# A change to a kernel

A Trainium2 kernel in raw Bass. Each change is traced through the code before it is run; then its result is given, and at the end why.

## The inputs

From the reference program:

~~~python
kernel_name = 'mk_audio_tower_d1_tok_audfeat1024_r4_648c46'
~~~

The reference program's inputs, by name, type and shape:

~~~text
x: float32 [8, 375, 128]
L0_tok_W: float32 [256, 640]
L0_tok_b: float32 [256]
L0_tok_gamma: float32 [256]
L0_tok_beta: float32 [256]
L0_tok_running_mean: float32 [256]
L0_tok_running_var: float32 [256]
L0_attn_attn_W: float32 [256, 768]
L0_attn_attn_b: float32 [768]
L0_attn_out_W: float32 [256, 256]
L0_attn_out_b: float32 [256]
L0_ffn_gate_w: float32 [16, 256]
L0_ffn_w1: float32 [16, 128, 256]
L0_ffn_w3: float32 [16, 128, 256]
L0_ffn_w2: float32 [16, 256, 128]
L0_ffn_sw1: float32 [128, 256]
L0_ffn_sw3: float32 [128, 256]
L0_ffn_sw2: float32 [256, 128]
~~~

## The kernel

This version passes the check below. Parts that the changes do not touch are left out, as marked.

~~~python
from contextlib import ExitStack
import numpy as np
import concourse.bass as bass
from concourse import mybir
B, T_IN, FEAT = 8, 375, 128
CONTEXT = 5
T = T_IN - (CONTEXT - 1)
D = 256
KC = D // 128
NT = -(-T // 128)
TP = NT * 128
ROWS = [min(128, T - 128 * t) for t in range(NT)]
H, HS = 16, 16
HH = H // 2
GROUPS = H // 4
PARTS = 3
# ... lines 17 to 20 left out
E, HID, TOPK = 16, 128, 4
N_WEIGHTS = 5
NE = E + 1
PICKS = TOPK + 1
C_EXPERT, C_WEIGHT, C_PLACE, C_OUTSIDE = D, D + PICKS, D + 2 * PICKS, D + 3 * PICKS
ROW = D + 3 * PICKS + 1
REGION = B * T + 128
MAX_TILES = (B * T * TOPK + E * 127) // 128
TILES_OF_ONE = -(-B * T // 128)
# ... lines 30 to 36 left out
VW = 32
F32 = mybir.dt.float32
BF16 = mybir.dt.bfloat16
U32 = mybir.dt.uint32
I32 = mybir.dt.int32
# ... lines 42 to 49 stand in the diff
             "rt": KC, "lg": 1, "rk": 1}
AHEAD = {"F": 2, "M": 1, "E": 0, "R": -1}
def stages(s):
    return {"F": s + 2 < B, "M": 0 <= s + 1 < B, "E": 0 <= s < B, "R": 0 <= s - 1 < B}
def work_plan():
    plan, held = {}, [None, None]
    for s in range(-2, B + 1):
        n = sum(stages(s)[stage] for _, _, stage in WORK) % 2
        for name, k, stage in WORK:
# ... lines 59 to 65 left out
for _s in range(1, B - 2):
    for _u in WORK:
        assert PLAN[_s, _u[0], _u[1]] == PLAN[1, _u[0], _u[1]]
def build(nc, xT_d, convw_d, vec_d, qkb_d, wqkv_d, wo_d, gate_d, w13_d, w2_d, out_d):
    with ExitStack() as ctx:
        def sb(name, shape, dt=F32):
            return ctx.enter_context(nc.sbuf_tensor(name, shape, dt))
# ... lines 73 to 77 left out
        expert_rows = nc.dram_tensor("expert_rows", (NE * REGION + 128, ROW), F32, kind="Internal").ap()
        results = nc.dram_tensor("results", (B * T * PICKS, D), F32, kind="Internal").ap()
# ... lines 80 to 84 left out
        qkb = sb("qkb", [128, 2, KC])
        wo = sb("wo", [128, KC, D])
        gate = sb("gate", [128, KC, E])
# ... lines 88 to 90 left out
        iota_e = sb("iota_e", [128, E])
# ... lines 92 to 94 left out
        resid = sb("resid", [128, B * NT, D])
        V = [sb(f"V{p}", [128, NT, H, VW]) for p in range(2)]
# ... lines 97 to 100 left out
        oT_raw = sb("oT_raw", [128, 2, TP])
        rden = sb("rden", [128, NT, 4])
        o = sb("o", [128, NT, D])
        oT = sb("oT", [128, KC, TP])
# ... lines 105 to 111 stand in the diff
        slot_no = sb("slot_no", [NE, SLOTS])
        tile_start = sb("tile_start", [NE, TILES_OF_ONE])
        up_to = sb("up_to", [NE, NE])
        ones_f = sb("ones_f", [NE, 128])
# ... lines 116 to 126 left out
        n2T = sb("n2T", [128, KC, TP])
        logit = sb("logit", [128, NT, E])
        top8 = sb("top8", [128, NT, 8])
        idx8 = sb("idx8", [128, NT, 8], U32)
        idxf = sb("idxf", [128, NT, TOPK])
        e4 = sb("e4", [128, NT, TOPK])
        esum = sb("esum", [128, NT])
        onehot = sb("onehot", [128, NT * TOPK, E])
        chosen = sb("chosen", [128, NT, E], BF16)
        position = sb("position", [128, NT, E])
        picked = sb("picked", [128, NT * TOPK, E])
        row_f = sb("row_f", [128, NT * TOPK])
        row_i = sb("row_i", [128, NT * TOPK], I32)
# ... lines 140 to 143 left out
        wqkv = sbe("wqkv", [128, KC, 3, D])
# ... lines 145 to 150 left out
        qkp = sbe("qkp", [128, 2, PARTS, KC, T], BF16)
        r1 = sbe("r1", [128, 2, T])
# ... lines 153 to 177 left out
        route_const, route_init = sem("route_const"), sem("route_init")
# ... lines 179 to 181 left out
        p2_done, parts_ready = sem("p2_done"), sem("parts_ready")
# ... lines 183 to 191 left out
        ln2_chain, rstd2_ready, n2_ready, shared_sent = sem("ln2_chain"), sem("rstd2_ready"), sem("n2_ready"), sem("shared_sent")
# ... lines 193 to 195 left out
        rt_chain, chosen_ready, margin_ready, e4_ready = sem("rt_chain"), sem("chosen_ready"), sem("margin_ready"), sem("e4_ready")
        position_ready, rows_sent, pad_const, pad_sent = sem("position_ready"), sem("rows_sent"), sem("pad_const"), sem("pad_sent")
# ... lines 198 to 207 left out
        evac = {name: sem(f"{name}_evacuated") for name in PER_BATCH}
        def wait(eng, s, value):
            if not isinstance(value, int) or value > 0:
                eng.wait_ge(s, value)
        def wait_apart(eng, s, value):
            wait(eng, s, value)
            if not isinstance(value, int):
                eng.sem_inc(waited, 1)
        def plan(s, name, k):
            return PLAN[s if isinstance(s, int) else 1, name, k]
        def steps(eng, step):
# ... lines 219 to 228 stand in the diff
        def octets(eng, octet):
            octet(0, DEEP, True, False)
            with eng.Fori(1, OCTETS - 1) as q:
                octet(q, DEEP, False, False)
# ... lines 233 to 235 left out
        def _(sp):
# ... lines 237 to 239 left out
            def step(s, p, F, M, X, R):
                f, m = s + 2, s + 1
                if F:
                    wait_apart(sp, conv_ready, NT * f)
                    sp.dma_start(xT[:], xT_d[bass.ds(f, 1)].rearrange("a p t -> (a p) t")).then_inc(x_in, 16)
                for half in range(2):
                    if M:
                        wait_apart(sp, evac["mt"], 2 * m + half + 1)
                        for i in range(PARTS):
                            sp.dma_start(Qs[1 - p][SROWS + i:SROWS + i + 1, half * HH:(half + 1) * HH, 0:T],
                                         nmT[i * HH:(i + 1) * HH, 0:T]).then_inc(nmax_in[half], 16)
                    if F:
                        wait_apart(sp, parts_ready, 4 * f + 2 * half + 2)
                        wait_apart(sp, stack_in[half], 16 * 12 * f)
                        sp.dma_start(qk_scratch[half].rearrange("q a p t -> p q a t"),
                                     qkp[:, :, :, half, :]).then_inc(qk_stored[half], 16)
                        if X:
                            wait_apart(sp, ex_ready, H * s + (half + 1) * HH)
                        wait_apart(sp, qk_stored[half], 16 * (f + 1))
                        for qk, (stack, part) in enumerate(((Qs, Q_PART), (Ks, K_PART))):
                            for c in range(len(part)):
                                sp.dma_start(stack[p][HS * c:HS * (c + 1), half * HH:(half + 1) * HH, 0:T],
                                             qk_scratch[half, qk, part[c]].rearrange("(h d) t -> d h t", d=HS)
                                             ).then_inc(stack_in[half], 16)
                if X and not M:
                    sp.wait_ge(v_mm_ready, NT * B)
                    sp.wait_ge(parts_ready, 4 * B)
                    sp.wait_ge(resid_ready, NT * B)
                    for half in range(2):
                        sp.wait_ge(qk_stored[half], 16 * B)
                    sp.wait_ge(n2_ready, NT * (B - 1))
                    for c in range(KC):
                        sp.dma_start(w13[:, c], w13_d[:, c]).then_inc(w_in, 16)
                    sp.wait_ge(ex_ready, H * (B - 1))
                    sp.dma_start(w2[:], w2_d).then_inc(w_in, 16)
# ... lines 275 to 283 stand in the diff
            slot_regs = [sp.alloc_register(f"row{u}") for u in range(DEEP)]
            region_regs = [sp.alloc_register(f"region{e}") for e in range(E)]
            sp.wait_ge(shared_sent, 16 * NT * B)
            sp.wait_ge(pad_sent, 16 * 2)
            sp.wait_ge(pv_ready, GROUPS * B)
            sp.wait_ge(masked, H * B)
            def load_slot(q, u, row, first):
# ... lines 291 to 294 left out
                sp.dma_start(rows[:, u, :], expert_rows[bass.ds(row, 128)]).then_inc(rows_in[u], 16)
            def octet(q, n):
                sp.load(slot_regs[0:n], slot_row_i[0:1, bass.ds(DEEP * q, n)])
# ... lines 298 to 303 left out
            for e in range(E):
                row = sp.snap(region_regs[e], min_val=0, max_val=NE * REGION)
                sp.dma_start(expert_rows[bass.ds(row, 128)], padding[:]).then_inc(pad_sent, 16)
# ... lines 307 to 310 left out
            sp.wait_ge(pad_sent, 16 * (E + 2))
            sp.wait_ge(rows_sent, 16 * NT * TOPK * B)
            with sp.Fori(SHARED_OCTETS, OCTETS - 1) as q:
# ... lines 314 to 317 left out
            def load(b, t):
                sp.dma_start(yc[0:ROWS[t], t, :], results[bass.ds(PICKS * (T * b + 128 * t), PICKS * ROWS[t])]
                             .rearrange("(p k) d -> p (k d)", k=PICKS)).then_inc(yc_in[t], 16)
            def store(b, t):
                wait_apart(sp, total_ready, NT * b + t + 1)
                sp.dma_start(out_d[bass.ds(T * b + 128 * t, ROWS[t])], total[0:ROWS[t], t, :]).then_inc(out_sent[t], 16)
# ... lines 324 to 331 left out
            for t in range(NT):
                sp.wait_ge(out_sent[t], 16 * B)
        @block.tensor
        def _(pe):
# ... lines 336 to 340 left out
            def step(s, p, F, M, X, R):
                f, m = s + 2, s + 1
                def bank(name, k):
                    b, was = plan(s, name, k)
                    if was is not None:
                        wait(pe, evac[was[0]], PER_BATCH[was[0]] * (s + was[2]) + was[1] + 1)
                    return work[:, b, :]
                def maxima_scores(h):
# ... lines 349 to 351 left out
                    wait(pe, mxa_done, H * m + h)
# ... lines 353 to 355 left out
                    wait(pe, mxb_done, H * m + h)
# ... lines 357 to 369 left out
                def weigh_values(g):
                    pe.wait_ge(masked, H * s + 4 * g + 4)
                    if g == 0:
                        pe.wait_ge(evac["v"], NT * (s + 1))
                    for kt in range(NT):
                        for j in range(4):
# ... lines 376 to 379 left out
                            mm = pe.matmul(pv[32 * j:32 * j + VW, g % 2, q0:T], V[p][:, kt, h, :], probs,
                                           start=(kt == 0), stop=(kt == NT - 1))
                    mm.then_inc(pv_ready, 1)
                def transpose_raw(g):
                    w = bank("onorm", g)
                    pe.wait_ge(raw_ready, GROUPS * s + g + 1)
                    for t in range(NT):
                        mm = pe.transpose(w[:, 128 * t:128 * (t + 1)], oT_raw[:, g % 2, 128 * t:128 * (t + 1)], ident[:])
                    mm.then_inc(rawt_ready, 1)
                def conv(t):
# ... lines 390 to 392 left out
                    for c in range(CONTEXT):
                        mm = pe.matmul(w[0:ROWS[t], 0:D], xT[:, 128 * t + c:128 * t + c + ROWS[t]], convw[:, c, :],
                                       start=(c == 0), stop=(c == CONTEXT - 1))
                    mm.then_inc(conv_ready, 1)
                def transpose_n1(t):
                    w = bank("n1t", t)
                    pe.wait_ge(n1_ready, NT * f + t + 1)
                    for c in range(KC):
                        mm = pe.transpose(w[:, 128 * c:128 * c + ROWS[t]], n1[0:ROWS[t], t, 128 * c:128 * (c + 1)],
                                          ident[0:ROWS[t], 0:ROWS[t]])
                    mm.then_inc(n1t_ready, 1)
                def project_qk(u):
                    w = bank("qk", u)
                    half, qk = u // 2, u % 2
                    if u == 0:
                        pe.wait_ge(evac["n1t"], NT * (f + 1))
                    for c in range(KC):
                        mm = pe.matmul(w[:, 0:T], wqkv[:, c, qk, 128 * half:128 * (half + 1)], n1T[:, c, 0:T],
                                       start=(c == 0), stop=(c == KC - 1))
                    mm.then_inc(qk_ready, 1)
                def project_v(t):
                    w = bank("v", t)
                    for c in range(KC):
                        mm = pe.matmul(w[0:ROWS[t], 0:D], n1T[:, c, 128 * t:128 * t + ROWS[t]], wqkv[:, c, 2, :],
                                       start=(c == 0), stop=(c == KC - 1))
                    mm.then_inc(v_mm_ready, 1)
                def transpose_maxima(half):
                    w = bank("mt", half)
                    pe.wait_ge(nm_chain, 8 * m + 4 * half + 4)
                    for t in range(NT):
                        mm = pe.transpose(w.bitcast(BF16)[0:PARTS * HH, 128 * t:128 * (t + 1)],
                                          nm_parts[:, t, :, :].rearrange("p a h -> p (a h)"), ident_bf[:])
                    mm.then_inc(nmt_ready, 1)
                def transpose_o(c):
                    w = bank("ot", c)
                    if c == 0:
                        pe.wait_ge(evac["onorm"], GROUPS * (s + 1))
                    for t in range(NT):
                        mm = pe.transpose(w[:, 128 * t:128 * (t + 1)], o[:, t, 128 * c:128 * (c + 1)], ident[:])
                    mm.then_inc(ott_ready, 1)
                def project_out(t):
                    w = bank("out", t)
                    if t == 0:
                        pe.wait_ge(evac["ot"], KC * (s + 1))
                    for c in range(KC):
                        mm = pe.matmul(w[0:ROWS[t], 0:D], oT[:, c, 128 * t:128 * t + ROWS[t]], wo[:, c, :],
                                       start=(c == 0), stop=(c == KC - 1))
                    mm.then_inc(out_ready, 1)
                def transpose_n2(c):
# ... lines 442 to 448 stand in the diff
                    w = bank("lg", 0)
                    pe.wait_ge(evac["rt"], KC * s)
                    for t in range(NT):
                        for c in range(KC):
                            mm = pe.matmul(w[:, E * t:E * (t + 1)], n2T[:, c, 128 * t:128 * (t + 1)], gate[:, c, :],
                                           start=(c == 0), stop=(c == KC - 1))
                    mm.then_inc(logits_ready, 1)
                def ranks():
                    w = bank("rk", 0)
                    pe.wait_ge(chosen_ready, s)
                    for t in range(NT + 1):
                        for before in range(min(t, NT - 1) + 1):
                            rows_before = tri_bf if before == t else ones_bf
                            last = before == min(t, NT - 1)
                            mm = pe.matmul(w[:, E * t:E * (t + 1)], rows_before[0:ROWS[before], :],
                                           chosen[0:ROWS[before], before, :], start=(before == 0), stop=last)
                    mm.then_inc(ranks_ready, 1)
                for h in range(H):
                    if M:
# ... lines 468 to 481 stand in the diff
                        transpose_maxima(0)
                    if X and h == 9:
                        transpose_raw(1)
                    if F and h in (10, 11):
                        project_qk(h - 10)
                    if R and h == 12:
# ... lines 488 to 492 left out
                    if F and h == 14:
                        project_qk(2)
                if F:
# ... lines 496 to 499 left out
                if F:
# ... lines 501 to 504 left out
                if M:
# ... lines 506 to 509 left out
                if F:
                    project_v(1)
                    project_v(2)
            steps(pe, step)
            pe.wait_ge(evac["rk"], B)
            pe.wait_ge(mxb_done, H * B)
            pe.transpose(mx[0:NE, 0, 0:128], next_row[:], ident[:]).then_inc(rows_no_ready, 1)
            pe.wait_ge(tb_chain, 3)
            pe.wait_ge(exp_done, H * B)
            pe.matmul(ex[0:NE, 0, 0:1], up_to[:], tiles[:], start=True, stop=True).then_inc(last_ready, 1)
            pe.wait_ge(tb_chain, 6)
            pe.wait_ge(raw_ready, GROUPS * B)
# ... lines 522 to 526 left out
            def transpose_rows(q, u):
                j = DEEP * q + u
                pe.wait_ge(rows_in[u], 16 * (q + 1))
                wait(pe, rowT_copied, j - 1)
                for c in range(KC):
                    mm = pe.transpose(work[:, u % 2, 128 * c:128 * (c + 1)], rows[:, u, 128 * c:128 * (c + 1)], ident[:])
                mm.then_inc(rowt_ready, 1)
            def hidden_units(j, u, e):
                pe.wait_ge(rowT_copied, j + 1)
                wait(pe, hidden_ready, j - 1)
                for c in range(KC):
                    mm = pe.matmul(ex[:, u % 2, 0:2 * HID], rowsT[:, u % 2, 128 * c:128 * (c + 1)],
                                   w13[:, c, bass.ds(e, 1), :].rearrange("p a h -> p (a h)"), start=(c == 0), stop=(c == KC - 1))
                mm.then_inc(hid_ready, 1)
            def transpose_hidden(j, u):
                pe.wait_ge(hidden_ready, j + 1)
                wait(pe, hiddenT_copied, j - 1)
                pe.transpose(mx[:, u % 2, 0:128], hidden[:, u % 2, :], ident[:]).then_inc(hiddent_ready, 1)
            def expert_out(j, u, e):
                pe.wait_ge(hiddenT_copied, j + 1)
                wait(pe, y_scaled, j - 1)
# ... lines 548 to 568 left out
        def _(act):
            act.wait_ge(prep, 1)
            def step(s, p, F, M, X, R):
# ... lines 572 to 579 left out
                def copy_raw(g):
                    act.wait_ge(pv_ready, GROUPS * s + g + 1)
                    nc.scalar.activation(oT_raw[:, g % 2, 0:T], pv[:, g % 2, 0:T], ACT.Copy).then_inc(raw_ready, 1)
                def copy_n1T(t):
                    act.wait_ge(n1t_ready, NT * f + t + 1)
                    w = bank("n1t", t).rearrange("p (c n) -> p c n", n=128)
                    nc.scalar.activation(n1T[:, :, 128 * t:128 * t + ROWS[t]], w[:, 0:KC, 0:ROWS[t]],
                                         ACT.Copy).then_inc(evac["n1t"], 1)
                def first_part(u):
                    half, qk = u // 2, u % 2
                    act.wait_ge(qk_ready, 4 * f + u + 1)
# ... lines 591 to 596 stand in the diff
                    nc.scalar.activation(nmT[:, 0:T], bank("mt", half).bitcast(BF16)[0:PARTS * HH, 0:T],
                                         ACT.Copy).then_inc(evac["mt"], 1)
                def copy_oT(c):
                    act.wait_ge(ott_ready, KC * s + c + 1)
                    nc.scalar.activation(oT[:, c, :], bank("ot", c)[:, 0:TP], ACT.Copy).then_inc(evac["ot"], 1)
                def copy_n2T(c):
                    act.wait_ge(n2t_ready, KC * (s - 1) + c + 1)
                    nc.scalar.activation(n2T[:, c, 0:T], bank("rt", c)[:, 0:T], ACT.Copy).then_inc(evac["rt"], 1)
                def choice_exponentials():
                    act.wait_ge(margin_ready, s)
                    nc.scalar.activation(e4[:], e4[:], ACT.Exp).then_inc(e4_ready, 1)
# ... lines 608 to 616 stand in the diff
                    if M and h == 9:
# ... lines 618 to 629 stand in the diff
                    copy_oT(1)
                if M:
                    copy_maxima(1)
            steps(act, step)
            act.wait_ge(table_ready, 2)
            def copy_rowsT(j, u):
                act.wait_ge(rowt_ready, j + 1)
                wait(act, hid_ready, j - 1)
                nc.scalar.activation(rowsT[:, u % 2, :], work[:, u % 2, 0:D], ACT.Copy).then_inc(rowT_copied, 1)
            def octet(q, n, first, last):
                for u in range(n):
# ... lines 641 to 644 left out
                    wait(act, hidden_ready, j - 1)
# ... lines 646 to 649 left out
        def _(dve):
# ... lines 651 to 657 left out
            for p in range(2):
                nc.vector.memset(V[p][:, :, :, HS:HS + 1], 1.0)
                nc.vector.memset(Ks[p][SROWS:XROWS, :, :], 1.0)
            dve.wait_ge(const_in, 16 * N_WEIGHTS)
# ... lines 662 to 668 stand in the diff
            nc.vector.tensor_tensor(bn_shift[:], mean, bn_scale[:], ALU.mult).then_inc(dve_const, 1)
            dve.wait_ge(dve_const, 5)
            nc.vector.tensor_tensor(bn_shift[:], beta, bn_shift[:], ALU.subtract).then_inc(dve_const, 1)
            def step(s, p, F, M, X, R):
# ... lines 673 to 681 left out
                def conv_evac(t):
                    n = NT * f + t
                    dve.wait_ge(conv_ready, n + 1)
                    nc.vector.tensor_tensor(u1[0:ROWS[t], t % 2, :], bank("conv", t)[0:ROWS[t], 0:D], conv_b[0:ROWS[t]],
                                            ALU.add).then_inc(evac["conv"], 1)
                    dve.wait_ge(evac["conv"], n + 1)
                    wait(dve, h_ready, n - 1)
                    nc.vector.scalar_tensor_tensor(out=u2[0:ROWS[t], t % 2, :], in0=u1[0:ROWS[t], t % 2, :], scalar=0.0,
                                                   in1=bn_scale[0:ROWS[t]], op0=ALU.max, op1=ALU.mult).then_inc(bn_ready, 1)
                def ln1_stats(t):
                    n = NT * f + t
                    wait_apart(dve, h_ready, n + 1)
                    nc.vector.bn_stats(stats[0:ROWS[t], t, :], hcur[0:ROWS[t], t, :]).then_inc(ln_chain, 1)
                    wait_apart(dve, ln_chain, 3 * n + 1)
                    nc.vector.bn_aggr(mv[0:ROWS[t], t, :], stats[0:ROWS[t], t, :]).then_inc(ln_chain, 1)
                    dve.wait_ge(ln_chain, 3 * n + 2)
                    nc.vector.tensor_scalar(mv[0:ROWS[t], t, 1:2], mv[0:ROWS[t], t, 1:2], EPS, None, ALU.add).then_inc(ln_chain, 1)
                def ln1_norm(t):
                    n = NT * f + t
                    dve.wait_ge(rstd_ready, n + 1)
                    nc.vector.tensor_scalar(n1[0:ROWS[t], t, :], hcur[0:ROWS[t], t, :], mv[0:ROWS[t], t, 0:1],
                                            rstd[0:ROWS[t], t:t + 1], ALU.subtract, ALU.mult).then_inc(n1_ready, 1)
                def residue(u):
                    half, qk = u // 2, u % 2
                    dve.wait_ge(p1_ready, 4 * f + u + 1)
                    wait(dve, parts_ready, 4 * f + u - 1)
                    nc.vector.scalar_tensor_tensor(out=r1[:, u % 2, :], in0=bank("qk", u)[:, 0:T], scalar=qkb[:, qk, half:half + 1],
                                                   in1=qkp[:, qk, 0, half, :], op0=ALU.add, op1=ALU.subtract
                                                   ).then_inc(evac["qk"], 1)
                def values(t):
# ... lines 712 to 715 left out
                    nc.vector.tensor_tensor(V[p][0:r, t, :, 0:HS], bank("v", t)[0:r, 0:D].rearrange("p (h d) -> p h d", h=H),
                                            v_b[0:r].rearrange("p (h d) -> p h d", h=H), ALU.add).then_inc(evac["v"], 1)
                def split_maxima(half):
                    n = 8 * m + 4 * half
                    src = nmax[:, :, half * HH:(half + 1) * HH]
                    dve.wait_ge(mxa_done, H * m + (half + 1) * HH)
                    dve.wait_ge(mxb_done, H * m + (half + 1) * HH)
                    wait(dve, nmt_ready, 2 * m + half)
# ... lines 724 to 730 left out
                def normalise(g):
                    dve.wait_ge(rawt_ready, GROUPS * s + g + 1)
                    if g:
                        dve.wait_ge(evac["onorm"], GROUPS * s + g)
                    w = bank("onorm", g)[:, 0:TP].rearrange("p (t j e) -> p t j e", t=NT, j=4)
                    nc.vector.reciprocal(rden[:], w[:, :, :, HS]).then_inc(rden_ready, 1)
                    dve.wait_ge(rden_ready, GROUPS * s + g + 1)
                    for t in range(NT):
                        last = nc.vector.tensor_tensor(
                            o[:, t, 64 * g:64 * (g + 1)].rearrange("p (j d) -> p j d", j=4), w[:, t, :, 0:HS],
                            rden[:, t, :].unsqueeze(2).to_broadcast([128, 4, HS]), ALU.mult)
                    last.then_inc(evac["onorm"], 1)
                def residual(t):
                    r, n = ROWS[t], NT * s + t
                    row = resid[0:r, bass.ds(n, 1), :].rearrange("p a d -> p (a d)")
                    dve.wait_ge(out_ready, n + 1)
                    nc.vector.tensor_tensor(row, bank("out", t)[0:r, 0:D], row, ALU.add).then_inc(evac["out"], 1)
                    wait_apart(dve, evac["out"], n + 1)
                    nc.vector.bn_stats(stats2[0:r, t, :], row).then_inc(ln2_chain, 1)
                    wait_apart(dve, ln2_chain, 3 * n + 1)
                    nc.vector.bn_aggr(mv2[0:r, t, :], stats2[0:r, t, :]).then_inc(ln2_chain, 1)
                    dve.wait_ge(ln2_chain, 3 * n + 2)
                    nc.vector.tensor_scalar(mv2[0:r, t, 1:2], mv2[0:r, t, 1:2], EPS, None, ALU.add).then_inc(ln2_chain, 1)
# ... lines 754 to 769 stand in the diff
                def route_top():
                    wait_apart(dve, evac["lg"], s)
                    for t in range(NT):
                        last = nc.vector.max(top8[:, t, :], logit[:, t, :])
                    last.then_inc(rt_chain, 1)
                def route_index():
                    wait_apart(dve, rt_chain, ROUTE_OPS * (s - 1) + 2)
                    for t in range(NT):
                        last = nc.vector.max_index(idx8[:, t, :], top8[:, t, :], logit[:, t, :])
                    last.then_inc(rt_chain, 1)
                    nc.vector.tensor_tensor(e4[:], top8[:, :, 0:TOPK], top8[:, :, 0:1].to_broadcast([128, NT, TOPK]),
                                            ALU.subtract).then_inc(margin_ready, 1)
# ... lines 782 to 788 stand in the diff
                                            ALU.is_equal).then_inc(rt_chain, 1)
                def route_chosen():
                    after(6)
                    nc.vector.tensor_reduce(position[:], onehot[:].rearrange("p (t k) e -> p t e k", k=TOPK),
                                            AX.X, ALU.add).then_inc(rt_chain, 1)
                    after(7)
                    nc.vector.tensor_copy(chosen[:], position[:]).then_inc(chosen_ready, 1)
                def route_weights():
                    dve.wait_ge(e4_ready, s)
                    nc.vector.tensor_reduce(esum[:], e4[:], AX.X, ALU.add).then_inc(rt_chain, 1)
# ... lines 799 to 805 stand in the diff
                    dve.wait_ge(ranks_ready, s)
                    dve.wait_ge(chosen_ready, s)
                    nc.vector.tensor_tensor(position[:], w[:, 0:NT * E].rearrange("p (t e) -> p t e", t=NT),
                                            next_row[:, 1:NE].unsqueeze(1).to_broadcast([128, NT, E]), ALU.add).then_inc(rt_chain, 1)
                    after(11)
                    nc.vector.tensor_tensor(next_row[:, 1:NE], next_row[:, 1:NE], w[:, NT * E:(NT + 1) * E],
                                            ALU.add).then_inc(evac["rk"], 1)
                    nc.vector.tensor_tensor(picked[:].rearrange("p (t k) e -> p t k e", k=TOPK),
                                            onehot[:].rearrange("p (t k) e -> p t k e", k=TOPK),
                                            position[:].unsqueeze(2).to_broadcast([128, NT, TOPK, E]), ALU.mult).then_inc(rt_chain, 1)
# ... lines 816 to 823 stand in the diff
                        maxima(h)
                    if R and h in ROUTE:
                        ROUTE[h]()
                    if F and 2 <= h < 5:
                        conv_evac(h - 2)
                    if F and 3 <= h < 6:
                        ln1_stats(h - 3)
                    if F and 4 <= h < 7:
# ... lines 832 to 834 left out
                    if M and h == 8:
# ... lines 836 to 838 left out
                    if F and h in (10, 11):
# ... lines 840 to 842 left out
                    if F and h == 14:
                        residue(2)
                if F:
                    residue(3)
                if M:
# ... lines 848 to 850 left out
                if F:
# ... lines 852 to 855 left out
                if F:
# ... lines 857 to 870 left out
            nc.vector.tensor_scalar(step_row[:], tiles[:].to_broadcast([NE, 128]), -128.0, float(REGION), ALU.mult, ALU.add).then_inc(tb_chain, 1)
# ... lines 872 to 878 left out
            nc.vector.tensor_scalar(slot_expert_i[:, 2:SLOTS + 2], pv[0:1, 0, 0:SLOTS], float(NE - 1), None, ALU.min).then_inc(table_ready, 1)
# ... lines 880 to 882 left out
            nc.vector.tensor_scalar(slot_row_i[:], slot_row[:], float(NE * REGION), None, ALU.min).then_inc(table_ready, 1)
            def copy_hiddenT(j, u):
                dve.wait_ge(hiddent_ready, j + 1)
                wait(dve, y_ready, j - 1)
                nc.vector.tensor_copy(hiddenT[:, u % 2, :], mx[:, u % 2, 0:128]).then_inc(hiddenT_copied, 1)
            def gated(j, u):
                dve.wait_ge(silu_ready, j + 1)
                wait(dve, hiddent_ready, j - 1)
                nc.vector.tensor_tensor(hidden[:, u % 2, :], silu[:, u % 2, :], ex[:, u % 2, HID:2 * HID],
                                        ALU.mult).then_inc(hidden_ready, 1)
            def places(q, u, first):
                j = DEEP * q + u
                dve.wait_ge(rows_in[u], 16 * (q + 1))
                wait(dve, place_chain, 2 * j)
# ... lines 897 to 926 left out
            def combine(b, t, first):
                r, n = ROWS[t], NT * b + t
# ... lines 929 to 937 left out
            with dve.Fori(1, B) as b:
# ... lines 939 to 941 left out
        def _(pool):
# ... lines 943 to 945 left out
            nc.gpsimd.affine_select(out=ident[:], in_=ident[:], pattern=[[-1, 128]], compare_op=ALU.not_equal, fill=1.0,
                                    base=0, channel_multiplier=1).then_inc(pool_const, 1)
            nc.gpsimd.affine_select(out=mask_bf[:], in_=mask_bf[:], pattern=[[0, 2], [-1, 128]], compare_op=ALU.is_ge,
                                    fill=NEG, base=0, channel_multiplier=1).then_inc(pool_const, 1)
            nc.gpsimd.iota(iota_e[:], pattern=[[1, E]], base=0, channel_multiplier=0,
                           allow_small_or_imprecise_dtypes=True).then_inc(pool_const, 1)
            nc.gpsimd.memset(tri_bf[:], 1.0).then_inc(route_const, 1)
            nc.gpsimd.memset(ones_bf[:], 1.0).then_inc(route_const, 1)
            pool.wait_ge(route_const, 1)
            nc.gpsimd.affine_select(out=tri_bf[:], in_=tri_bf[:], pattern=[[1, 128]], compare_op=ALU.is_gt,
                                    fill=0.0, base=0, channel_multiplier=-1).then_inc(route_const, 1)
            nc.gpsimd.memset(padding[:], 0.0).then_inc(pad_const, 1)
# ... lines 958 to 976 stand in the diff
            nc.gpsimd.memset(neg_half[:], -0.5).then_inc(pool_const, 1)
            nc.gpsimd.tensor_scalar(bn_shift[:], var, EPS, None, ALU.add).then_inc(pool_const, 1)
            pool.wait_ge(pool_const, 7)
            nc.gpsimd.tensor_tensor(bn_scale[:], bn_shift[:], neg_half[:], ALU.pow).then_inc(pool_const, 1)
            pool.wait_ge(dve_const, 6)
            def step(s, p, F, M, X, R):
                f = s + 2
                def mask(h):
                    wait_apart(pool, exp_done, H * s + h + 1)
                    blocks = P[:, h % 8, :, 0:128]
                    nc.gpsimd.affine_select(out=blocks, in_=blocks, pattern=[[0, 2], [1, 128]], compare_op=ALU.is_ge,
                                            fill=0.0, base=0, channel_multiplier=-1)
                    block = P[:, h % 8, 1, T - 128:T]
                    nc.gpsimd.affine_select(out=block, in_=block, pattern=[[1, 128]], compare_op=ALU.is_ge,
                                            fill=0.0, base=0, channel_multiplier=-1).then_inc(masked, 1)
                def shift(t):
                    r, n = ROWS[t], NT * f + t
# ... lines 994 to 996 left out
                    nc.gpsimd.tensor_tensor(resid[0:r, bass.ds(n, 1), :].rearrange("p a d -> p (a d)"), hcur[0:r, t, :],
                                            out_b[0:r], ALU.add).then_inc(resid_ready, 1)
                def inverse_deviation(t, chain, moments, out, n, ready):
                    pool.wait_ge(chain, 3 * n + 3)
                    nc.gpsimd.tensor_tensor(out[0:ROWS[t], t:t + 1], moments[0:ROWS[t], t, 1:2], neg_half[0:ROWS[t], 0:1],
# ... lines 1002 to 1009 stand in the diff
                for h in range(H):
                    if X:
                        mask(h)
                    if F and 2 <= h < 5:
# ... lines 1014 to 1036 stand in the diff
                    wait_apart(pool, y_scaled, DEEP * q + u + 1)
                    nc.gpsimd.indirect_dma_start(
                        out=results, out_offset=bass.IndirectOffsetOnAxis(ap=place_i[:, u:u + 1], axis=0),
                        in_=scaled[:, u, :], in_offset=None, bounds_check=B * T * PICKS - 1, oob_is_err=False
                    ).then_inc(result_sent[u], 16)
            octets(pool, octet)
            def shared(b, t, first):
                r, n = ROWS[t], NT * b + t
# ... lines 1045 to 1047 left out
                nc.gpsimd.tensor_tensor(total[0:r, t, :], yc[0:r, t, TOPK * D:PICKS * D],
                                        resid[0:r, bass.ds(n, 1), :].rearrange("p a d -> p (a d)"), ALU.add).then_inc(shared_ready, 1)
            for t in range(NT):
                shared(0, t, True)
            with pool.Fori(1, B) as b:
                for t in range(NT):
                    shared(b, t, False)
def kernel(x, L0_tok_W, L0_tok_b, L0_tok_gamma, L0_tok_beta, L0_tok_running_mean, L0_tok_running_var,
# ... lines 1056 to 1064 left out
    arrays = {
# ... lines 1066 to 1069 left out
        "qkb": qkv_b[:, 0:2, :].transpose(1, 0, 2).reshape(2, KC, 128).transpose(2, 0, 1),
        "wqkv": qkv_w.transpose(0, 2, 1, 3).reshape(KC, 128, 3, D).transpose(1, 0, 2, 3),
# ... lines 1072 to 1083 left out
~~~

## The check

Each version is built for the chip and then run in the instruction-level simulator with its race detector on. The run must end, and the outputs must be finite and agree with the reference within bounds. A version can fail by a data race, a semaphore race, a deadlock, NaN or inf, wrong values, a read of memory that it has not written, or a refusal by the build. The simulator fills memory that was never written with NaN and refuses most reads of bytes that still belong to an earlier tile.

## Change 1, to the kernel above

~~~diff
--- before.py
+++ after.py
@@ -42,8 +42,8 @@
 ALU = mybir.AluOpType
 ACT = mybir.ActivationFunctionType
 AX = mybir.AxisListType
-WORK = ([("rt", 0, "R"), ("rt", 1, "R"), ("conv", 0, "F"), ("conv", 1, "F"), ("lg", 0, "R"), ("conv", 2, "F"), ("onorm", 0, "E")] + [("n1t", t, "F") for t in range(NT)]
-        + [("mt", 0, "M"), ("onorm", 1, "E"), ("qk", 0, "F"), ("qk", 1, "F"), ("rk", 0, "R"), ("onorm", 2, "E"), ("qk", 2, "F"),
+WORK = ([("conv", 0, "F"), ("rt", 0, "R"), ("conv", 1, "F"), ("rt", 1, "R"), ("conv", 2, "F"), ("onorm", 0, "E"), ("lg", 0, "R")]
+        + [("n1t", t, "F") for t in range(NT)] + [("mt", 0, "M"), ("onorm", 1, "E"), ("qk", 0, "F"), ("qk", 1, "F"), ("rk", 0, "R"), ("onorm", 2, "E"), ("qk", 2, "F"),
            ("qk", 3, "F"), ("onorm", 3, "E"), ("v", 0, "F"), ("ot", 0, "E"), ("ot", 1, "E"), ("mt", 1, "M")]
         + [("out", t, "E") for t in range(NT)] + [("v", 1, "F"), ("v", 2, "F")])
 PER_BATCH = {"conv": NT, "n1t": NT, "qk": 4, "v": NT, "onorm": GROUPS, "ot": KC, "mt": 2, "out": NT,
@@ -105,7 +105,7 @@
         stats2 = sb("stats2", [128, NT, 6])
         mv2 = sb("mv2", [128, NT, 2])
         rstd2 = sb("rstd2", [128, NT])
-        n2 = sb("n2", [128, NT, ROW])
+        n2s = [sb(f"n2_{p}", [128, NT, ROW]) for p in range(2)]
         tri_bf = sb("tri_bf", [128, 128], BF16)
         ones_bf = sb("ones_bf", [128, 128], BF16)
         padding = sb("padding", [128, ROW])
@@ -219,10 +219,10 @@
             step(-2, 0, True, False, False, False)
             step(-1, 1, True, True, False, False)
             step(0, 0, True, True, True, False)
-            with eng.Fori(0, (B - 4) // 2) as pair:
+            step(1, 1, True, True, True, True)
+            with eng.Fori(1, (B - 2) // 2) as pair:
+                step(2 * pair, 0, True, True, True, True)
                 step(2 * pair + 1, 1, True, True, True, True)
-                step(2 * pair + 2, 0, True, True, True, True)
-            step(B - 3, 1, True, True, True, True)
             step(B - 2, 0, False, True, True, True)
             step(B - 1, 1, False, False, True, True)
             step(B, 0, False, False, False, True)
@@ -275,9 +275,9 @@
                 if R:
                     wait_apart(sp, position_ready, s)
                     for t in range(NT):
-                        sp.dma_start(expert_rows[bass.ds(T * (s - 1) + 128 * t, ROWS[t])], n2[0:ROWS[t], t, :]
+                        sp.dma_start(expert_rows[bass.ds(T * (s - 1) + 128 * t, ROWS[t])], n2s[1 - p][0:ROWS[t], t, :]
                                      ).then_inc(shared_sent, 16)
-            sp.wait_ge(pad_const, 4)
+            sp.wait_ge(pad_const, 5)
             for row in (B * T, NE * REGION):
                 sp.dma_start(expert_rows[row:row + 128], padding[:]).then_inc(pad_sent, 16)
             steps(sp, step)
@@ -442,7 +442,7 @@
                     w = bank("rt", c)
                     pe.wait_ge(n2_ready, NT * s)
                     for t in range(NT):
-                        mm = pe.transpose(w[:, 128 * t:128 * t + ROWS[t]], n2[0:ROWS[t], t, 128 * c:128 * (c + 1)],
+                        mm = pe.transpose(w[:, 128 * t:128 * t + ROWS[t]], n2s[1 - p][0:ROWS[t], t, 128 * c:128 * (c + 1)],
                                           ident[0:ROWS[t], 0:ROWS[t]])
                     mm.then_inc(n2t_ready, 1)
                 def gate_logits():
@@ -468,14 +468,14 @@
                         maxima_scores(h)
                     if X:
                         exp_scores(h)
-                    if R and h < KC:
-                        transpose_n2(h)
                     if F and 2 <= h < 5:
                         conv(h - 2)
-                    if R and h == 3:
-                        gate_logits()
+                    if R and 2 <= h < 2 + KC:
+                        transpose_n2(h - 2)
                     if X and h == 5:
                         transpose_raw(0)
+                    if R and h == 5:
+                        gate_logits()
                     if F and 6 <= h < 9:
                         transpose_n1(h - 6)
                     if M and h == 9:
@@ -591,6 +591,10 @@
                     wait(act, qk_stored[half], 16 * f)
                     nc.scalar.activation(qkp[:, qk, 0, half, :], bank("qk", u)[:, 0:T], ACT.Identity,
                                          bias=qkb[:, qk, half:half + 1]).then_inc(p1_ready, 1)
+                def second_part(u):
+                    half, qk = u // 2, u % 2
+                    act.wait_ge(evac["qk"], 4 * f + u + 1)
+                    nc.scalar.activation(qkp[:, qk, 1, half, :], r1[:, u % 2, :], ACT.Copy).then_inc(p2_done, 1)
                 def copy_maxima(half):
                     act.wait_ge(nmt_ready, 2 * m + half + 1)
                     wait(act, nmax_in[1 - half], 16 * PARTS * (m + half))
@@ -608,9 +612,9 @@
                 for h in range(H):
                     if X:
                         exponentials(h)
-                    if R and h < KC:
-                        copy_n2T(h)
-                    if R and h == 8:
+                    if R and 2 <= h < 2 + KC:
+                        copy_n2T(h - 2)
+                    if R and h == 9:
                         choice_exponentials()
                     if F and 6 <= h < 9:
                         copy_n1T(h - 6)
@@ -618,12 +622,16 @@
                         copy_maxima(0)
                     if F and h in (10, 11):
                         first_part(h - 10)
+                    if F and h in (11, 12):
+                        second_part(h - 11)
                     if X and h in (4, 8, 12):
                         copy_raw(h // 4 - 1)
                     if F and h == 14:
                         first_part(2)
                 if F:
                     first_part(3)
+                    second_part(2)
+                    second_part(3)
                 if X:
                     copy_raw(3)
                     copy_oT(0)
@@ -662,7 +670,7 @@
             nc.vector.tensor_scalar(wqkv[:, :, 0, :], wqkv[:, :, 0, :], HS ** -0.5, None, ALU.mult)
             nc.vector.tensor_scalar(qkb[:, 0, :], qkb[:, 0, :], HS ** -0.5, None, ALU.mult).then_inc(prep, 1)
             dve.wait_ge(pool_const, 8)
-            dve.wait_ge(route_init, 12)
+            dve.wait_ge(route_init, 15)
             nc.vector.tensor_copy(ident_bf[:], ident[:]).then_inc(dve_const, 1)
             nc.vector.tensor_tensor(bn_scale[:], gamma, bn_scale[:], ALU.mult).then_inc(dve_const, 1)
             dve.wait_ge(dve_const, 4)
@@ -754,16 +762,13 @@
                 def ln2_norm(t):
                     r, n = ROWS[t], NT * s + t
                     dve.wait_ge(rstd2_ready, n + 1)
-                    if t == 0:
-                        wait(dve, rows_sent, 16 * NT * TOPK * s)
-                        wait(dve, shared_sent, 16 * NT * s)
-                    nc.vector.tensor_scalar(n2[0:r, t, 0:D], resid[0:r, bass.ds(n, 1), :].rearrange("p a d -> p (a d)"),
+                    nc.vector.tensor_scalar(n2s[p][0:r, t, 0:D], resid[0:r, bass.ds(n, 1), :].rearrange("p a d -> p (a d)"),
                                             mv2[0:r, t, 0:1], rstd2[0:r, t:t + 1],
                                             ALU.subtract, ALU.mult).then_inc(n2_ready, 1)
                 def after(k):
                     dve.wait_ge(rt_chain, ROUTE_OPS * (s - 1) + k)
                 def route_logits():
-                    nc.vector.tensor_scalar(n2[:, :, C_PLACE:C_PLACE + PICKS], n2[:, :, C_PLACE:C_PLACE + PICKS], float(PICKS * T), None,
+                    nc.vector.tensor_scalar(n2s[1 - p][:, :, C_PLACE:C_PLACE + PICKS], n2s[1 - p][:, :, C_PLACE:C_PLACE + PICKS], float(2 * PICKS * T), None,
                                             ALU.add).then_inc(rt_chain, 1)
                     dve.wait_ge(logits_ready, s)
                     nc.vector.tensor_copy(logit[:].rearrange("p t e -> p (t e)"), bank("lg", 0)[:, 0:NT * E]).then_inc(evac["lg"], 1)
@@ -782,7 +787,7 @@
                 def route_onehot():
                     after(3)
                     nc.vector.tensor_copy(idxf[:], idx8[:, :, 0:TOPK]).then_inc(rt_chain, 1)
-                    nc.vector.tensor_copy(n2[:, :, C_EXPERT:C_EXPERT + TOPK], idx8[:, :, 0:TOPK]).then_inc(rt_chain, 1)
+                    nc.vector.tensor_copy(n2s[1 - p][:, :, C_EXPERT:C_EXPERT + TOPK], idx8[:, :, 0:TOPK]).then_inc(rt_chain, 1)
                     after(5)
                     nc.vector.tensor_tensor(onehot[:], iota_e[:].unsqueeze(1).to_broadcast([128, NT * TOPK, E]),
                                             idxf[:].rearrange("p t k -> p (t k)").unsqueeze(2).to_broadcast([128, NT * TOPK, E]),
@@ -799,7 +804,7 @@
                     after(8)
                     nc.vector.reciprocal(esum[:], esum[:]).then_inc(rt_chain, 1)
                     after(9)
-                    nc.vector.tensor_tensor(n2[:, :, C_WEIGHT:C_WEIGHT + TOPK], e4[:], esum[:].unsqueeze(2).to_broadcast([128, NT, TOPK]),
+                    nc.vector.tensor_tensor(n2s[1 - p][:, :, C_WEIGHT:C_WEIGHT + TOPK], e4[:], esum[:].unsqueeze(2).to_broadcast([128, NT, TOPK]),
                                             ALU.mult).then_inc(rt_chain, 1)
                 def route_positions():
                     w = bank("rk", 0)
@@ -816,8 +821,10 @@
                     after(12)
                     nc.vector.tensor_reduce(row_f[:], picked[:], AX.X, ALU.add).then_inc(rt_chain, 1)
                     after(13)
+                    wait(dve, rows_sent, 16 * NT * TOPK * (s - 1))
+                    wait(dve, shared_sent, 16 * NT * (s - 1))
                     nc.vector.tensor_copy(row_i[:], row_f[:]).then_inc(position_ready, 1)
-                ROUTE = {4: route_logits, 5: route_top, 6: route_index, 7: route_onehot, 8: route_chosen, 10: route_weights,
+                ROUTE = {6: route_logits, 7: route_top, 8: route_index, 9: route_onehot, 10: route_chosen, 11: route_weights,
                          13: route_positions}
                 for h in range(H):
                     if M:
@@ -958,19 +965,21 @@
             pool.wait_ge(pad_const, 1)
             nc.gpsimd.memset(padding[:, C_EXPERT:C_EXPERT + PICKS], -2.0).then_inc(pad_const, 1)
             nc.gpsimd.memset(padding[:, C_OUTSIDE:C_OUTSIDE + 1], float(B * T * PICKS)).then_inc(pad_const, 1)
-            nc.gpsimd.memset(n2[:], 0.0).then_inc(pad_const, 1)
-            pool.wait_ge(pad_const, 4)
-            nc.gpsimd.memset(n2[:, :, C_EXPERT + TOPK:C_EXPERT + PICKS], -1.0).then_inc(route_init, 1)
-            nc.gpsimd.memset(n2[:, :, C_WEIGHT + TOPK:C_WEIGHT + PICKS], 1.0).then_inc(route_init, 1)
-            nc.gpsimd.iota(n2[:, :, C_PLACE:C_PLACE + PICKS], pattern=[[PICKS * 128, NT], [1, PICKS]], base=-PICKS * T,
-                           channel_multiplier=PICKS, allow_small_or_imprecise_dtypes=True).then_inc(route_init, 1)
+            nc.gpsimd.memset(n2s[0][:], 0.0).then_inc(pad_const, 1)
+            nc.gpsimd.memset(n2s[1][:], 0.0).then_inc(pad_const, 1)
+            pool.wait_ge(pad_const, 5)
+            for p, n2 in enumerate(n2s):
+                nc.gpsimd.memset(n2[:, :, C_EXPERT + TOPK:C_EXPERT + PICKS], -1.0).then_inc(route_init, 1)
+                nc.gpsimd.memset(n2[:, :, C_WEIGHT + TOPK:C_WEIGHT + PICKS], 1.0).then_inc(route_init, 1)
+                nc.gpsimd.iota(n2[:, :, C_PLACE:C_PLACE + PICKS], pattern=[[PICKS * 128, NT], [1, PICKS]], base=PICKS * T * (p - 2),
+                               channel_multiplier=PICKS, allow_small_or_imprecise_dtypes=True).then_inc(route_init, 1)
             for dst, pattern, per_partition in (
                     (slot_no[:], [[1, SLOTS]], 0), (slot_offset[:], [[128, SLOTS]], 0), (tile_start[:], [[128, TILES_OF_ONE]], 0),
                     (region_start[:], [[0, 1]], REGION), (next_row[:], [[REGION, NE]], 0), (up_to[:], [[1, NE]], -1)):
                 nc.gpsimd.iota(dst, pattern=pattern, base=0, channel_multiplier=per_partition,
                                allow_small_or_imprecise_dtypes=True).then_inc(route_init, 1)
             nc.gpsimd.memset(ones_f[:], 1.0).then_inc(route_init, 1)
-            pool.wait_ge(route_init, 10)
+            pool.wait_ge(route_init, 13)
             nc.gpsimd.tensor_scalar(up_to[:], up_to[:], 0.0, None, ALU.is_ge).then_inc(route_init, 1)
             nc.gpsimd.memset(next_row[:, 0:1], float(B * T)).then_inc(route_init, 1)
             pool.wait_ge(vec_in, 16)
@@ -1002,8 +1011,6 @@
                                             ALU.pow).then_inc(ready, 1)
                 def parts(u):
                     half, qk, n = u // 2, u % 2, 4 * f + u
-                    wait_apart(pool, evac["qk"], n + 1)
-                    nc.gpsimd.tensor_copy(qkp[:, qk, 1, half, :], r1[:, u % 2, :]).then_inc(p2_done, 1)
                     pool.wait_ge(p2_done, n + 1)
                     nc.gpsimd.tensor_tensor(qkp[:, qk, 2, half, :], r1[:, u % 2, :], qkp[:, qk, 1, half, :],
                                             ALU.subtract).then_inc(parts_ready, 1)
@@ -1014,23 +1021,26 @@
                         shift(h - 2)
                     if F and 3 <= h < 6:
                         inverse_deviation(h - 3, ln_chain, mv, rstd, NT * f + h - 3, rstd_ready)
-                    if F and h in (10, 11):
-                        parts(h - 10)
-                    if F and h == 14:
-                        parts(2)
+                    if F and h in (11, 12):
+                        parts(h - 11)
                 if F:
+                    parts(2)
                     parts(3)
+                def send(t):
+                    for k in range(TOPK):
+                        n = TOPK * t + k
+                        nc.gpsimd.indirect_dma_start(
+                            out=expert_rows, out_offset=bass.IndirectOffsetOnAxis(ap=row_i[0:ROWS[t], n:n + 1], axis=0),
+                            in_=n2s[1 - p][0:ROWS[t], t, :], in_offset=None).then_inc(rows_sent, 16)
                 if R:
                     wait_apart(pool, position_ready, s)
-                    for t in range(NT):
-                        for k in range(TOPK):
-                            n = TOPK * t + k
-                            nc.gpsimd.indirect_dma_start(
-                                out=expert_rows, out_offset=bass.IndirectOffsetOnAxis(ap=row_i[0:ROWS[t], n:n + 1], axis=0),
-                                in_=n2[0:ROWS[t], t, :], in_offset=None).then_inc(rows_sent, 16)
+                    send(0)
                 if X:
                     for t in range(NT):
                         inverse_deviation(t, ln2_chain, mv2, rstd2, NT * s + t, rstd2_ready)
+                if R:
+                    send(1)
+                    send(2)
             steps(pool, step)
             def octet(q, n, first, last):
                 for u in range(n):
~~~

### Trace

1. Hunks in order.
- `WORK`: new order for the two work PSUM banks, with `rt` and `conv` interleaved and `lg` after `onorm 0`.
- `n2` becomes `n2s[0]` and `n2s[1]`.
- `steps`: step 1 is peeled; the loop covers `2*pair` and `2*pair+1` from pair 1.
- SP: the shared send reads `n2s[1 - p]`; the `pad_const` wait is 5.
- PE: `transpose_n2` moves to h=2,3 and `gate_logits` to h=5.
- ACT: new `second_part` writes part 1 of `qkp`; `copy_n2T` moves to h=2,3 and the exponentials to h=9.
- DVE: `route_init` wait is 15; the waits on sends move from `ln2_norm` to `route_positions`; place columns step by `2 * PICKS * T`; `ROUTE` hours shift.
- Pool: both buffers are initialised; the copy in `parts` is removed; `parts` moves to h=11,12 and the tail; sends are split around `inverse_deviation`.

2. Does `WORK` match PE issue order? For a full step PE now issues h=2 `conv(0)`, `transpose_n2(0)`; h=3 `conv(1)`, `transpose_n2(1)`; h=4 `conv(2)`; h=5 `transpose_raw(0)`, `gate_logits`; h=6..8 `n1t`. That is exactly the new list. Relative banks, taking conv0 as b0, are rt0 b1, conv1 b0, rt1 b1, conv2 b0, onorm0 b1, lg b0, n1t0 b1, n1t1 b0, n1t2 b1. Seven entries precede n1t0 both before and after, so later parity is unchanged.

3. Can bank waits form a cycle? conv1 needs conv0 evacuated (DVE h=2). rt1 needs rt0 (ACT h=2). conv2 needs conv1 (DVE h=3), onorm0 needs rt1 (ACT h=3), and lg needs conv2 (DVE h=4). n1t1 at PE h=7 needs lg, drained by `route_logits` at DVE h=6, whose own wait needs PE h=5 and which stands behind `maxima(6)`, fed at PE h=6. n1t0 at PE h=6 now needs onorm0 drained, where previously n1t1 at h=7 did. A `normalise(0)` placed at DVE h=7 behind `maxima(7)` would close a cycle; at h=5 or 6 it would not. Its call lies in left-out lines. Printed consumers such as `conv_evac` and `copy_n1T` sit at their producer's hour, but that does not prove this placement. No printed line shows the cycle; it remains a risk.

4. Short steps. At s=6 there is no F: rt0, rt1, onorm0, lg, mt0. onorm0 waits for rt0, lg for rt1, mt0 for onorm0, and every drain is earlier. At s=8 the list is rt0, rt1, lg, rk; lg waits for rt0 and rk for rt1. No cycle appears.

5. Loop trips. With B=8, `Fori(1, 3)` gives pairs 1 and 2, so steps 2, 3, 4, 5. Explicit steps are -2, -1, 0, 1, then 6, 7, 8. Each runs once, and p equals s mod 2 throughout. Peeled step 1 is an integer; `PLAN[1]` serves the loop under the assertion for s=1..5.

6. Buffer parity. `ln2_norm` at step s writes `n2s[p]` with batch s; step s+1 has opposite p and reads `n2s[1 - p]`, the same buffer. Batch 0: written at s=0 into buffer 0, read at s=1 from `n2s[0]`. Batch 7: buffer 1, read at s=8 with p=0 from `n2s[1]`. PE waits `n2_ready` for `NT * s`, which is batches 0..s-1. All agree.

7. Place values. The iota base is `PICKS * T * (p - 2)`: -3710 for buffer 0 and -1855 for buffer 1. Adding 3710 gives 0 for batch 0 and 1855 for batch 1; the next pass over buffer 0 gives 3710 for batch 2. All equal PICKS*T*batch. The fixed expert -1 and weight 1 columns are set in both buffers, and the `C_OUTSIDE` column is zeroed by both memsets.

8. Initial counts. `pad_const` now receives 1 + 2 + 2 = 5; both waits say 5. `route_init` receives 2*3 + 6 + 1 = 13, then the two updates make 15, as DVE waits. The place columns and zeroes are therefore complete before DVE enters its steps. A stale constant in a left-out wait cannot be excluded.

9. Is a buffer overwritten while its sends read it? Buffer 0 holds batch 0, sent in step 1. It is next written by `ln2_norm` in step 2. Before that, at h=13 of step 2, DVE waits `rows_sent >= 192` and `shared_sent >= 48`, which are all twelve row DMAs and three shared DMAs of batch 0. In step 3 the waits are 384 and 96, before batch 3 enters buffer 1. The last `ln2_norm`, step 7, follows a wait for batches 0..5, and batch 5 was the last in buffer 1.

10. Route columns earlier in the step: in step 3, `route_logits` changes place columns of buffer 0 at h=6. Batch 0's sends from that buffer were awaited in step 2, so this is ordered. `row_i` is overwritten directly after the waits, which cover all of the preceding batch's indirect reads, including deferred `send(1)` and `send(2)`.

11. Can those DMA waits be met by a mixture of increments? Batch s-1's sends need `position_ready` at s, and that increment comes after the waits for s-1 batches. Thus only the counted DMAs have been issued. The full-total wait meets the Trainium skill's DMA completion rule in "DMA: Bandwidth & Descriptors". At step 1 the thresholds are zero and `wait` skips them; `row_i` has no prior reader.

12. ACT `second_part(u)`. DVE `residue(u)` writes `r1` and increments `evac["qk"]`; ACT waits for 4f+u+1, copies to bf16 and increments `p2_done`; Pool waits for that count, then reads both `r1` and part 1. The removed Pool wait on `evac["qk"]` is carried transitively. Reuse of an `r1` half by residue(u+2) waits `parts_ready` 4f+u+1, so both readers are finished. Old `qkp` readers are covered by `first_part`'s `qk_stored` wait upstream. An fp32 SBUF source and a bf16 SBUF output are legal for ACT. Part 2 subtracts the actual rounded part 1, so the split stays consistent.

13. Cycle through those additions? ACT h=11 waits residue(0) of DVE h=10, which needs `first_part(0)` at ACT h=10. ACT h=12 waits residue(1), which follows `route_weights` at DVE h=11; that needs `e4_ready` from ACT h=9, itself fed by DVE h=8. Residue(2) at h=14 needs parts(0), issued by Pool at h=11. In the tail ACT issues first_part(3), second_part(2), second_part(3); residue(3) needs first_part(3) and parts(1), already possible. Pool no longer delays masks 14 and 15. Closed.

14. Routing sequence. `transpose_n2` and `copy_n2T` share h=2,3; logits precede DVE h=6; top, index, onehot, chosen follow in the old count order at 7, 8, 9, 10. PE `ranks` at h=12 waits `chosen_ready` from h=10. DVE h=13 waits old sends only, issued at the prior Pool tail after its deviations; those deviations depend on prior-step residuals, never on the current h=13.

15. Overlaid expert weights: SP waits `parts_ready` 4*B before loading `w13`, which also covers ACT's new copies through `p2_done`. The extra buffer costs 3*272*4 = 3264 bytes per partition; the full total cannot be formed.

16. Weighing: no printed line yields a failure. The riskiest new access is `ln2_norm` into the buffer sent one step earlier; `wait(dve, rows_sent, 16 * NT * TOPK * (s - 1))` with its `shared_sent` partner closes it. Residual risks are the unseen `normalise(0)` hour and space. The forecast is a pass.

Verdict before the run: it passes the check (chance of passing: 86 in 100).

### Result

The version passed the check.

## Why change 1 passed

A near version failed with a semaphore race:

~~~text
SemaphoreRace: SP (I-332) increments semaphore 145:shared_sent from 48 to 64 and is not ordered after DVE (I-6032)'s wait for it >= 48, which can be met by SP (I-225) (incremented it to 48) and also by this update: on hardware the wait may pass after either.
~~~

From that version to this one:

~~~diff
--- before.py
+++ after.py
@@ -763,7 +763,4 @@
                     r, n = ROWS[t], NT * s + t
                     dve.wait_ge(rstd2_ready, n + 1)
-                    if t == 0:
-                        wait(dve, rows_sent, 16 * NT * TOPK * (s - 1))
-                        wait(dve, shared_sent, 16 * NT * (s - 1))
                     nc.vector.tensor_scalar(n2s[p][0:r, t, 0:D], resid[0:r, bass.ds(n, 1), :].rearrange("p a d -> p (a d)"),
                                             mv2[0:r, t, 0:1], rstd2[0:r, t:t + 1],
@@ -826,4 +823,5 @@
                     after(13)
                     wait(dve, rows_sent, 16 * NT * TOPK * (s - 1))
+                    wait(dve, shared_sent, 16 * NT * (s - 1))
                     nc.vector.tensor_copy(row_i[:], row_f[:]).then_inc(position_ready, 1)
                 ROUTE = {6: route_logits, 7: route_top, 8: route_index, 9: route_onehot, 10: route_chosen, 11: route_weights,
~~~

The tightest place is the reuse of an `n2s` buffer. `ln2_norm` at step s overwrites the buffer that held batch s-2, which SP and Pool sent during step s-1. `route_positions` now waits for `rows_sent` at `16 * NT * TOPK * (s - 1)` and `shared_sent` at `16 * NT * (s - 1)`, just before the copy to `row_i` that increments `position_ready`. At s=2 these are 192 and 48.

SP issues the next shared sends only after `wait_apart(sp, position_ready, s)`. So no later increment of `shared_sent` can happen before DVE has passed its wait, and the wait has one meaning.

The near version had the `shared_sent` wait only in `ln2_norm`, after `position_ready` was raised. SP could then already be sending the next batch. The message shows this: SP raises `shared_sent` "from 48 to 64" and is not ordered after DVE's wait for `>= 48`. The threshold 48 fits s=2. The message names no `rows_sent` race, and that version already had the `rows_sent` wait before `position_ready`; its second `rows_sent` wait came after it. The single-meaning rule comes from the message; the order that satisfies it comes from the code.

On a chip. No chip run of this version is shown, and a pass in the simulator leaves that open.

The trace in hindsight. The forecast was right. Step 11 decided it, with step 9 for the buffer reuse: the waits precede the increment of `position_ready`.

Step 13 is false in "Pool no longer delays masks 14 and 15": `mask(h)` already preceded `parts(2)` at h=14, so moving `parts(2)` frees only mask 15, while `parts(0)` and `parts(1)` still precede later masks.

Step 14 is false in "issued at the prior Pool tail after its deviations": `send(0)` comes before `inverse_deviation`, only `send(1)` and `send(2)` come after, and the shared sends are SP's. Neither changes the finding.

Step 3's hour for `normalise(0)`, the placement of `ranks` at h=12 in step 14, step 8's unseen waits and step 15's space total rested on left-out lines; the pass settles these for the build and simulator.

To carry over. When a wait that guards buffer reuse is moved, check that it stands before the increment that lets the sender issue its next DMAs on the same semaphore, or that the next DMAs' increments are ordered after those that the wait counts; with neither, the next batch's increments can meet the wait too.
